# A change to a kernel

A Trainium2 kernel in raw Bass. Each change is traced through the code before it is run; then its result is given, and at the end why.

## The inputs

From the reference program:

~~~python
kernel_name = 'mk_dlrm_tower_d1_rec_r8_f7dd68'
~~~

The reference program's inputs, by name, type and shape:

~~~text
dense_ctx: float32 [2048, 16]
ids: int32 [2048, 26]
tbl_0: float32 [12500, 32]
tbl_1: float32 [1000, 32]
tbl_2: float32 [1250, 32]
tbl_3: float32 [125000, 32]
tbl_4: float32 [1250, 32]
tbl_5: float32 [12500, 32]
tbl_6: float32 [125000, 32]
tbl_7: float32 [125000, 32]
tbl_8: float32 [12500, 32]
tbl_9: float32 [1000, 32]
tbl_10: float32 [12500, 32]
tbl_11: float32 [1000, 32]
tbl_12: float32 [1000, 32]
tbl_13: float32 [12500, 32]
tbl_14: float32 [1000, 32]
tbl_15: float32 [125000, 32]
tbl_16: float32 [125000, 32]
tbl_17: float32 [1000, 32]
tbl_18: float32 [1250, 32]
tbl_19: float32 [12500, 32]
tbl_20: float32 [12500, 32]
tbl_21: float32 [1000, 32]
tbl_22: float32 [1000, 32]
tbl_23: float32 [1250, 32]
tbl_24: float32 [1250, 32]
tbl_25: float32 [125000, 32]
W_top1: float32 [272, 512]
b_top1: float32 [512]
W_top2: float32 [512, 256]
b_top2: float32 [256]
W_top3: float32 [256, 1]
L0_rec_W1: float32 [128, 26, 26]
L0_rec_b1: float32 [128]
L0_rec_W2: float32 [128, 128, 26]
L0_rec_b2: float32 [128]
~~~

## The kernel

This version passes the check below. Lines that stand in the diff are not repeated here, as marked.

~~~python
import concourse.bass as bass
from concourse import mybir
from contextlib import ExitStack
FIELDS = 26
EMB = 32
# ... lines 6 to 12 stand in the diff
VARS = FIELDS + 1
ONE = HALF
VW0 = HALF + 1
def tri(n):
    return n * (n + 1) // 2
def tri_row(n, a):
    return a * n - a * (a - 1) // 2
U_T1 = 0
U_T2 = U_T1 + tri(B1)
U_11 = U_T2 + tri(B2)
U_X = U_11 + 1
U_1U = U_X + B1 * B2
U_ROWS = U_1U + HALF
W_X = 0
W_GAP = W_X + B1 * B2
W_T1 = 64
W_T2 = W_T1 + tri(B1)
W_ROWS = W_T2 + tri(B2)
COL_W = U_ROWS
COL_X = COL_W + W_ROWS
COLS = COL_X + HALF * HALF
X_PER = P // HALF
KINDS = {"u": (U_ROWS, 0, 1 + HALF), "w": (W_ROWS, 1 + HALF, 1 + HALF), "i": (W_ROWS, 2 + 2 * HALF, HALF),
         "x0": (X_PER * HALF, 2 + 3 * HALF, 1), "x1": ((HALF - X_PER) * HALF, 3 + 3 * HALF, 1)}
M_TILES = 4 + 3 * HALF
PER_BANK = 512 // (VARS * QUADS)
BANKS = EMB // PER_BANK
FILLS = 2 * BANKS
def dlrm_tower(nc, dense_t, ids, tables, w_top1, b_top1, w_top2, b_top2, w_top3, w1, b1, w2, b2, y):
    fp32 = mybir.dt.float32
    i32 = mybir.dt.int32
    ALU = mybir.AluOpType
    ACT = mybir.ActivationFunctionType
# ... lines 46 to 57 stand in the diff
            return ctx.enter_context(nc.sbuf_tensor(name, shape, dt))
        def ps(name, shape):
            return ctx.enter_context(nc.psum_tensor(name, shape, fp32))
# ... lines 61 to 74 stand in the diff
        b2_sb = sb("b2_sb", [P, 1])
        b2_k = sb("b2_k", [P, 1])
        ident = sb("ident", [P, P])
        wt1 = sb("wt1", [P, 2, m1 * P])
        wt1_dense = sb("wt1_dense", [n_dense, m1 * P])
        wt2 = sb("wt2", [P, m1, m2 * P])
        wt3 = sb("wt3", [P, m2])
        bt1 = sb("bt1", [P, m1])
        bt2 = sb("bt2", [P, m2])
        dense_sb = sb("dense_sb", [n_dense, rows])
        z_sb = sb("z_sb", [P, 2, rows])
        h1_sb = sb("h1_sb", [P, m1, rows])
        h2_sb = sb("h2_sb", [P, m2, rows])
        y_sb = sb("y_sb", [1, rows])
        bank = [ps(f"bank{i}", [P, 512]) for i in range(RING)]
# ... lines 90 to 95 stand in the diff
        mlp_loaded = sem("mlp_loaded")
        dense_loaded = sem("dense_loaded")
        consts_set = sem("consts_set")
        ident_zeroed = sem("ident_zeroed")
        ident_set = sem("ident_set")
        w1_diag_set = sem("w1_diag_set")
        w1_summed = sem("w1_summed")
        v_filled = sem("v_filled")
        v_copied = sem("v_copied")
        v_added = sem("v_added")
        v_folded = sem("v_folded")
        wt_filled = sem("wt_filled")
        wt_copied = sem("wt_copied")
# ... lines 109 to 115 stand in the diff
        bank_filled = sem("bank_filled")
        bank_emptied = sem("bank_emptied")
        cross_moved = sem("cross_moved")
        z_filled = sem("z_filled")
        z_copied = sem("z_copied")
        h1_filled = sem("h1_filled")
        h1_ready = sem("h1_ready")
        h2_filled = sem("h2_filled")
        h2_ready = sem("h2_ready")
        y_filled = sem("y_filled")
# ... lines 126 to 132 stand in the diff
            "w": [v[:, u, COL_W:COL_X] for u in range(HALF)] + [w1_pairs[:, COL_W:COL_X]],
            "i": [v[:, i, COL_X:COL_X + W_ROWS] for i in range(HALF)],
            "x0": [w1_pairs[:, COL_X:COL_X + X_PER * HALF]],
            "x1": [w1_pairs[:, COL_X + X_PER * HALF:COLS]],
        }
        lots = []
        for kind, sources in turns.items():
            size, first, _ = KINDS[kind]
            lots += [(size, first + k, sources[k:k + 4]) for k in range(0, len(sources), 4)]
        TRIANGLES = ((U_T1, B1, 0), (U_T2, B2, B1), (COL_W + W_T1, B1, HALF), (COL_W + W_T2, B2, HALF + B1))
        block = ctx.enter_context(nc.Block())
        @block.sync
        def _(sp):
            sp.dma_start(ids_all[:, :, :], ids).then_inc(ids_loaded, 16)
            sp.dma_start(w1_sb[:, :, :], w1).then_inc(w1_loaded, 16)
            sp.dma_start(w1_pairs[:, U_11:U_11 + 1], b1).then_inc(w1_loaded, 16)
            sp.dma_start(w2_sb[:, :, :], w2).then_inc(w2_loaded, 16)
            sp.dma_start(b2_sb[:, :], b2).then_inc(w2_loaded, 16)
            sp.dma_start(wt1[:, :, :], w_top1[0:2 * HC, :].rearrange("(k p) m -> p k m", p=P)).then_inc(mlp_loaded, 16)
            sp.dma_start(wt1_dense[:, :], w_top1[2 * HC:2 * HC + n_dense, :]).then_inc(mlp_loaded, 16)
            sp.dma_start(wt2[:, :, :], w_top2.rearrange("(k p) m -> p k m", p=P)).then_inc(mlp_loaded, 16)
# ... lines 154 to 186 stand in the diff
                        gath[s][:, f, :], None, tables[f],
                        bass.IndirectOffsetOnAxis(idx[s][:, f:f + 1], 0)).then_inc(gathered[s], 16)
            nc.gpsimd.memset(ident[:, :], 0.0).then_inc(ident_zeroed, 1)
            pool.wait_ge(ident_zeroed, 1)
# ... lines 191 to 201 stand in the diff
            for first, size, field in TRIANGLES:
                for a in range(size):
                    col = first + tri_row(size, a)
                    last = nc.scalar.copy(w1_pairs[:, col:col + 1], w1_sb[:, field + a, field + a:field + a + 1])
            last.then_inc(w1_diag_set, 1)
            act.wait_ge(w2_loaded, 32)
            nc.scalar.mul(b2_k[:, :], b2_sb[:, :], float(EMB)).then_inc(b2_scaled, 1)
# ... lines 209 to 226 stand in the diff
                    size, first, count = KINDS["w" if i else "u"]
                    own = slice(0, ONE + 1) if i else slice(ONE, VARS)
                    inner = slice(VW0, VARS) if i else slice(0, ONE)
                    part = slice(W_T1, W_ROWS) if i else slice(0, W_T1)
# ... lines 231 to 283 stand in the diff
            for first, pf in ((U_X, 0), (COL_W + W_X, HALF)):
                qf = pf + B1
                nc.vector.tensor_tensor(
                    w1_pairs[:, first:first + B1 * B2].rearrange("p (a b) -> p a b", b=B2),
                    w1_sb[:, pf:qf, qf:qf + B2],
                    w1_sb[:, qf:qf + B2, pf:qf].rearrange("p b a -> p a b"), ALU.add)
            nc.vector.tensor_tensor(
                w1_pairs[:, COL_X:].rearrange("p (w u) -> p w u", u=HALF), w1_sb[:, HALF:, 0:HALF],
                w1_sb[:, 0:HALF, HALF:].rearrange("p u w -> p w u"), ALU.add)
            for first, size, field in TRIANGLES:
                for a in range(size - 1):
                    col = first + tri_row(size, a) + 1
                    f = field + a
                    last = nc.vector.tensor_tensor(
                        w1_pairs[:, col:col + size - 1 - a], w1_sb[:, f, f + 1:field + size],
                        w1_sb[:, f + 1:field + size, f], ALU.add)
            last.then_inc(w1_summed, 1)
            def fold():
                cross = v[:, :, COL_X:].rearrange("p j (w u) -> p j w u", u=HALF)
                x_u = v[:, :, U_X:U_1U].rearrange("p j (a b) -> p j a b", b=B2)
                x_w = v[:, :, COL_W + W_X:COL_W + W_GAP].rearrange("p j (a b) -> p j a b", b=B2)
                first, second = [], []
                for t1, t2, f, x, across in ((U_T1, U_T2, 0, x_u, cross),
                                             (COL_W + W_T1, COL_W + W_T2, HALF, x_w,
                                              cross.rearrange("p j w u -> p j u w"))):
                    g = HALF - f
                    others = slice(g, g + HALF)
                    for t, n, lo in ((t1, B1, 0), (t2, B2, B1)):
                        for a in range(n):
                            at = t + tri_row(n, a)
                            first.append((v[:, others, at:at + n - a], across[:, f + lo + a, :, lo + a:lo + n]))
                            if a + 1 < n:
                                second.append((v[:, others, at + 1:at + n - a],
                                               across[:, f + lo + a + 1:f + lo + n, :, lo + a].rearrange(
                                                   "p b o -> p o b")))
                    first.append((x[:, others, :, :], across[:, f + B1:f + HALF, :, 0:B1].rearrange(
                        "p b o a -> p o a b")))
                    second.append((x[:, others, :, :], across[:, f:f + B1, :, B1:HALF].rearrange(
                        "p a o b -> p o a b")))
                    for a in range(B1):
                        at = t1 + tri_row(B1, a)
                        outer = slice(f + B1, f + HALF)
                        first.append((v[:, outer, at:at + B1 - a],
                                      x[:, f + a:f + B1, a, :].rearrange("p m b -> p b m")))
                        if a + 1 < B1:
                            second.append((v[:, outer, at + 1:at + B1 - a],
                                           x[:, f + a, a + 1:, :].rearrange("p m b -> p b m")))
                    for b in range(B2):
                        at = t2 + tri_row(B2, b)
                        outer = slice(f, f + B1)
                        first.append((v[:, outer, at:at + B2 - b],
                                      x[:, f + B1 + b:f + HALF, :, b].rearrange("p m a -> p a m")))
                        if b + 1 < B2:
                            second.append((v[:, outer, at + 1:at + B2 - b], x[:, f + B1 + b, :, b + 1:]))
                dve.wait_ge(v_copied, FIELDS)
                for kept, left in first:
                    last = nc.vector.tensor_tensor(kept, kept, left, ALU.add)
                last.then_inc(v_added, 1)
                dve.wait_ge(v_added, 1)
                for kept, left in second:
                    last = nc.vector.tensor_tensor(kept, kept, left, ALU.add)
                last.then_inc(v_added, 1)
                dve.wait_ge(v_added, 2)
                inner = v[:, 0:HALF, COL_X:COL_X + W_ROWS]
# ... lines 348 to 356 stand in the diff
                dve.wait_ge(transposed, 2 * (t + 1))
                if free is not None:
                    dve.wait_ge(bank_filled, free)
# ... lines 360 to 391 stand in the diff
            pe.wait_ge(w1_diag_set, 1)
            pe.wait_ge(w1_summed, 1)
            for j in range(FIELDS):
                if j >= RING:
# ... lines 396 to 488 stand in the diff
    from concourse.bass_utils import run_bass_kernel_spmd
    nc = bacc.Bacc("TRN2", target_bir_lowering=False, num_devices=1)
    a = {k: np.asarray(x) for k, x in inputs.items()}
    batch = a["ids"].shape[0]
    ids = a["ids"].reshape(batch // P, EMB, QUADS, FIELDS).transpose(2, 1, 0, 3).reshape(P, batch // P, FIELDS)
    arrays = {"dense_t": a["dense_ctx"].T, "ids": ids}
    for f in range(FIELDS):
        arrays[f"tbl_{f}"] = a[f"tbl_{f}"]
    arrays["w_top1"] = a["W_top1"]
    arrays["b_top1"] = a["b_top1"].reshape(-1, P).T
    arrays["w_top2"] = a["W_top2"]
    arrays["b_top2"] = a["b_top2"].reshape(-1, P).T
    arrays["w_top3"] = a["W_top3"].reshape(-1, P).T
    arrays["w1"] = a["L0_rec_W1"]
    arrays["b1"] = a["L0_rec_b1"].reshape(HC, 1)
    arrays["w2"] = a["L0_rec_W2"].transpose(1, 2, 0)
    arrays["b2"] = a["L0_rec_b2"].reshape(HC, 1)
    arrays = {f"in_{k}": np.ascontiguousarray(x) for k, x in arrays.items()}
    ap = {k[3:]: nc.dram_tensor(k, x.shape, mybir.dt.from_np(x.dtype), kind="ExternalInput").ap()
          for k, x in arrays.items()}
    y = nc.dram_tensor("y", (1, batch), mybir.dt.float32, kind="ExternalOutput").ap()
    dlrm_tower(nc, ap["dense_t"], ap["ids"], [ap[f"tbl_{f}"] for f in range(FIELDS)], ap["w_top1"], ap["b_top1"],
               ap["w_top2"], ap["b_top2"], ap["w_top3"], ap["w1"], ap["b1"], ap["w2"], ap["b2"], y)
    r = run_bass_kernel_spmd(nc, [arrays], core_ids=[0])
    return r.results[0]["y"].reshape(batch, 1)
~~~

## The check

Each version is built for the chip and then run in the instruction-level simulator with its race detector on. The run must end, and the outputs must be finite and agree with the reference within bounds. A version can fail by a data race, a semaphore race, a deadlock, NaN or inf, wrong values, a read of memory that it has not written, or a refusal by the build. The simulator fills memory that was never written with NaN and refuses most reads of bytes that still belong to an earlier tile.

## Change 1, to the kernel above

~~~diff
--- before.py
+++ after.py
@@ -6,7 +6,7 @@
 HC = 128
 P = 128
 QUADS = P // EMB
-PAIRED = 2
+SLOTS = 2
 RING = 4
 HALF = FIELDS // 2
 B1, B2 = 7, HALF - 7
@@ -46,12 +46,11 @@
     batch = dense_t.shape[1]
     n_dense = dense_t.shape[0]
     tiles = batch // P
-    steps = tiles // PAIRED
-    rows = PAIRED * P
+    rows = P
     m1 = w_top1.shape[1] // P
     m2 = w_top2.shape[1] // P
-    assert FILLS * PAIRED % RING == 0 and 2 * HC + n_dense == w_top1.shape[0] and m1 % 2 == 0
-    assert M_TILES * rows >= FIELDS * COLS and COLS <= 512
+    assert FILLS % RING == 0 and tiles % SLOTS == 0 and 2 * HC + n_dense == w_top1.shape[0]
+    assert COLS <= 512 and m1 * rows <= 512 and m2 * rows <= 512
     ctx = ExitStack()
     with ctx:
         def sb(name, shape, dt=fp32):
@@ -61,14 +60,17 @@
         def sem(name):
             return ctx.enter_context(nc.semaphore(name))
         ids_all = sb("ids_all", [P, tiles, FIELDS], i32)
-        idx = [sb(f"idx{s}", [P, FIELDS], i32) for s in range(PAIRED)]
-        gath = [sb(f"gath{s}", [P, FIELDS, EMB]) for s in range(PAIRED)]
-        emb_t = [sb(f"emb_t{s}", [P, EMB, VARS]) for s in range(PAIRED)]
-        diag = [sb(f"diag{s}", [P, EMB, VARS, QUADS]) for s in range(PAIRED)]
-        prod = [[sb(f"prod_u{s}", [P, EMB, U_ROWS]), sb(f"prod_w{s}", [P, EMB, W_ROWS])] for s in range(PAIRED)]
+        idx = [sb(f"idx{s}", [P, FIELDS], i32) for s in range(SLOTS)]
+        gath = [sb(f"gath{s}", [P, FIELDS, EMB]) for s in range(SLOTS)]
+        emb_t = [sb(f"emb_t{s}", [P, EMB, VARS]) for s in range(SLOTS)]
+        diag = [sb(f"diag{s}", [P, EMB, VARS, QUADS]) for s in range(SLOTS)]
+        v_space = sb("v_space", [P, FIELDS * COLS])
+        v = v_space[:, :].rearrange("p (j c) -> p j c", c=COLS)
+        prod = [[sb("prod_u0", [P, EMB, U_ROWS])[:, :, :], sb("prod_w0", [P, EMB, W_ROWS])[:, :, :]],
+                [sb("prod_u1", [P, EMB, U_ROWS])[:, :, :],
+                 v_space[:, 0:EMB * W_ROWS].rearrange("p (c x) -> p c x", x=W_ROWS)]]
         mom = sb("mom", [P, M_TILES, rows])
         fold_w = sb("fold_w", [P, M_TILES, HC])
-        v = mom[:, :, :].rearrange("p j b -> p (j b)")[:, 0:FIELDS * COLS].rearrange("p (j c) -> p j c", c=COLS)
         w1_sb = sb("w1_sb", [P, FIELDS, FIELDS])
         w1_pairs = sb("w1_pairs", [P, COLS])
         w2_sb = sb("w2_sb", [P, FIELDS, HC])
@@ -90,6 +92,7 @@
         z_ps = ps("z_ps", [P, 2, rows])
         h1_ps = ps("h1_ps", [P, m1, rows])
         h2_ps = ps("h2_ps", [P, m2, rows])
+        y_ps = ps("y_ps", [1, rows])
         ids_loaded = sem("ids_loaded")
         w1_loaded = sem("w1_loaded")
         w2_loaded = sem("w2_loaded")
@@ -109,7 +112,7 @@
         b2_scaled = sem("b2_scaled")
         idx_staged = sem("idx_staged")
         tile_begun = sem("tile_begun")
-        gathered = [sem(f"gathered{s}") for s in range(PAIRED)]
+        gathered = [sem(f"gathered{s}") for s in range(SLOTS)]
         transposed = sem("transposed")
         diag_ready = sem("diag_ready")
         prod_ready = [sem("prod_u_ready"), sem("prod_w_ready")]
@@ -126,7 +129,7 @@
         y_copied = sem("y_copied")
         y_stored = sem("y_stored")
         W1_LOADS, MLP_LOADS = 2, 6
-        CONSTS = 4 * PAIRED
+        CONSTS = 4 * SLOTS - 1
         PARTS = 2
         turns = {
             "u": [w1_pairs[:, 0:U_ROWS]] + [v[:, HALF + w, 0:U_ROWS] for w in range(HALF)],
@@ -154,33 +157,33 @@
             sp.dma_start(wt3[:, :], w_top3).then_inc(mlp_loaded, 16)
             sp.dma_start(bt1[:, :], b_top1).then_inc(mlp_loaded, 16)
             sp.dma_start(bt2[:, :], b_top2).then_inc(mlp_loaded, 16)
-            def load_dense(n):
-                sp.dma_start(dense_sb[:, :], dense_t[:, bass.ds(n * rows, rows)]).then_inc(dense_loaded, 16)
-            def store_y(n):
-                sp.wait_ge(y_copied, n + 1)
-                sp.dma_start(y[:, bass.ds(n * rows, rows)], y_sb[:, :]).then_inc(y_stored, 16)
-            def move_cross(n):
-                sp.wait_ge(bank_emptied, PARTS * (FILLS * (PAIRED * n + 1) + BANKS))
+            def load_dense(t):
+                sp.dma_start(dense_sb[:, :], dense_t[:, bass.ds(t * rows, rows)]).then_inc(dense_loaded, 16)
+            def store_y(t):
+                sp.wait_ge(y_copied, t + 1)
+                sp.dma_start(y[:, bass.ds(t * rows, rows)], y_sb[:, :]).then_inc(y_stored, 16)
+            def move_cross(t):
+                sp.wait_ge(bank_emptied, PARTS * (FILLS * t + BANKS))
                 for w in range(HALF):
                     kind, at = ("x0", w) if w < X_PER else ("x1", w - X_PER)
                     sp.dma_start(mom[at * HALF:(at + 1) * HALF, KINDS[kind][1], :],
                                  mom[U_1U:U_ROWS, KINDS["u"][1] + 1 + w, :]).then_inc(cross_moved, 16)
             load_dense(0)
             move_cross(0)
-            with sp.Fori(1, steps) as n:
-                sp.wait_ge(h1_filled, m1 * n)
-                load_dense(n)
-                store_y(n - 1)
-                move_cross(n)
-            store_y(steps - 1)
-            sp.wait_ge(y_stored, 16 * steps)
+            with sp.Fori(1, tiles) as t:
+                sp.wait_ge(h1_filled, t)
+                load_dense(t)
+                move_cross(t)
+                store_y(t - 1)
+            store_y(tiles - 1)
+            sp.wait_ge(y_stored, 16 * tiles)
         @block.gpsimd
         def _(pool):
-            def gather(n, s, free):
+            def gather(t, s, free):
                 if free is not None:
                     pool.wait_ge(transposed, free)
-                nc.gpsimd.tensor_copy(idx[s][:, :], ids_all[:, PAIRED * n + s, :]).then_inc(idx_staged, 1)
-                pool.wait_ge(idx_staged, PAIRED * n + s + 1)
+                nc.gpsimd.tensor_copy(idx[s][:, :], ids_all[:, t, :]).then_inc(idx_staged, 1)
+                pool.wait_ge(idx_staged, t + 1)
                 pool.sem_inc(tile_begun, 1)
                 for f in range(FIELDS):
                     nc.gpsimd.indirect_dma_start(
@@ -191,11 +194,11 @@
             nc.gpsimd.affine_select(out=ident[:, :], in_=ident[:, :], compare_op=ALU.not_equal, fill=1.0, base=0,
                                     pattern=[[-1, P]], channel_multiplier=1).then_inc(ident_set, 1)
             pool.wait_ge(ids_loaded, 16)
-            for s in range(PAIRED):
-                gather(0, s, None)
-            with pool.Fori(1, steps) as n:
-                for s in range(PAIRED):
-                    gather(n, s, 2 * (PAIRED * n + s - 1))
+            for s in range(SLOTS):
+                gather(s, s, None)
+            with pool.Fori(1, tiles // SLOTS) as n:
+                for s in range(SLOTS):
+                    gather(SLOTS * n + s, s, 2 * (SLOTS * (n - 1) + s + 1))
         @block.scalar
         def _(act):
             act.wait_ge(w1_loaded, 16 * W1_LOADS)
@@ -209,18 +212,19 @@
             for j in range(FIELDS):
                 act.wait_ge(v_filled, j + 1)
                 nc.scalar.copy(v[:, j, :], bank[j % RING][:, 0:COLS]).then_inc(v_copied, 1)
-            for k, (size, at, sources) in enumerate(lots):
-                act.wait_ge(wt_filled, k + 1)
-                nc.scalar.copy(fold_w[0:size, at:at + len(sources), :],
-                               bank[k % RING][0:size, 0:len(sources) * HC].rearrange(
-                                   "p (j h) -> p j h", h=HC)).then_inc(wt_copied, 1)
+            def copy_fold_w():
+                for k, (size, at, sources) in enumerate(lots):
+                    act.wait_ge(wt_filled, k + 1)
+                    nc.scalar.copy(fold_w[0:size, at:at + len(sources), :],
+                                   bank[k % RING][0:size, 0:len(sources) * HC].rearrange(
+                                       "p (j h) -> p j h", h=HC)).then_inc(wt_copied, 1)
             act.wait_ge(mlp_loaded, 16 * MLP_LOADS)
             act.wait_ge(b2_scaled, 1)
-            def empty_banks(n, s, i):
+            def empty_banks(t, i):
                 for k in range(BANKS):
-                    fill = FILLS * s + BANKS * i + k
-                    act.wait_ge(bank_filled, FILLS * PAIRED * n + fill + 1)
-                    at = s * P + k * PER_BANK * QUADS
+                    fill = BANKS * i + k
+                    act.wait_ge(bank_filled, FILLS * t + fill + 1)
+                    at = k * PER_BANK * QUADS
                     src = bank[fill % RING][:, 0:PER_BANK * VARS * QUADS].rearrange(
                         "p (g j r) -> p j g r", j=VARS, r=QUADS)
                     dst = mom[:, :, at:at + PER_BANK * QUADS].rearrange("p j (g r) -> p j g r", r=QUADS)
@@ -231,53 +235,50 @@
                     _, first_i, count_i = KINDS["i"]
                     nc.scalar.copy(dst[0:size, first:first + count], src[0:size, own]).then_inc(bank_emptied, 1)
                     nc.scalar.copy(dst[part, first_i:first_i + count_i], src[part, inner]).then_inc(bank_emptied, 1)
-            def relu_h1(n):
+            def relu_h1(t):
+                act.wait_ge(h1_filled, t + 1)
                 for m in range(m1):
-                    act.wait_ge(h1_filled, m1 * n + m // 2 * 2 + 2)
-                    nc.scalar.activation(h1_sb[:, m, :], h1_ps[:, m, :], ACT.Relu,
-                                         bias=bt1[:, m:m + 1]).then_inc(h1_ready, 1)
-            def relu_h2(n):
-                act.wait_ge(h2_filled, m2 * (n + 1))
+                    last = nc.scalar.activation(h1_sb[:, m, :], h1_ps[:, m, :], ACT.Relu, bias=bt1[:, m:m + 1])
+                last.then_inc(h1_ready, 1)
+            def relu_h2(t):
+                act.wait_ge(h2_filled, t + 1)
                 for m in range(m2):
-                    nc.scalar.activation(h2_sb[:, m, :], h2_ps[:, m, :], ACT.Relu,
-                                         bias=bt2[:, m:m + 1]).then_inc(h2_ready, 1)
-            def copy_y(n, stored):
-                act.wait_ge(y_filled, n + 1)
+                    last = nc.scalar.activation(h2_sb[:, m, :], h2_ps[:, m, :], ACT.Relu, bias=bt2[:, m:m + 1])
+                last.then_inc(h2_ready, 1)
+            def copy_y(t, stored):
+                act.wait_ge(y_filled, t + 1)
                 if stored is not None:
                     act.wait_ge(y_stored, stored)
-                nc.scalar.copy(y_sb[:, :], h2_ps[0:1, 0, :]).then_inc(y_copied, 1)
-            def copy_z(n):
-                act.wait_ge(z_filled, n + 1)
-                nc.scalar.copy(z_sb[:, 0, :], z_ps[:, 0, :]).then_inc(z_copied, 1)
-                nc.scalar.activation(z_sb[:, 1, :], z_ps[:, 1, :], ACT.Identity,
-                                     bias=b2_k[:, :]).then_inc(z_copied, 1)
-            for s in range(PAIRED):
-                for i in range(2):
-                    empty_banks(0, s, i)
+                nc.scalar.copy(y_sb[:, :], y_ps[:, :]).then_inc(y_copied, 1)
+            def copy_z(t):
+                act.wait_ge(z_filled, t + 1)
+                nc.scalar.copy(z_sb[:, 0, :], z_ps[:, 0, :])
+                nc.scalar.activation(z_sb[:, 1, :], z_ps[:, 1, :], ACT.Identity, bias=b2_k[:, :]).then_inc(z_copied, 1)
+            for i in range(2):
+                empty_banks(0, i)
+            copy_fold_w()
             copy_z(0)
-            def step(n, stored):
-                act.wait_ge(z_filled, n)
-                empty_banks(n, 0, 0)
-                relu_h1(n - 1)
-                empty_banks(n, 0, 1)
-                relu_h2(n - 1)
-                empty_banks(n, 1, 0)
-                copy_y(n - 1, stored)
-                empty_banks(n, 1, 1)
-                copy_z(n)
-            step(1, None)
-            with act.Fori(2, steps) as n:
-                step(n, 16 * (n - 1))
-            relu_h1(steps - 1)
-            relu_h2(steps - 1)
-            copy_y(steps - 1, 16 * (steps - 1))
+            def tile(t, stored):
+                act.wait_ge(z_filled, t)
+                empty_banks(t, 0)
+                relu_h1(t - 1)
+                empty_banks(t, 1)
+                relu_h2(t - 1)
+                copy_y(t - 1, stored)
+                copy_z(t)
+            tile(1, None)
+            with act.Fori(2, tiles) as t:
+                tile(t, 16 * (t - 1))
+            relu_h1(tiles - 1)
+            relu_h2(tiles - 1)
+            copy_y(tiles - 1, 16 * (tiles - 1))
         @block.vector
         def _(dve):
-            for s in range(PAIRED):
+            for s in range(SLOTS):
                 nc.vector.memset(emb_t[s][:, :, ONE:VW0], 1.0).then_inc(consts_set, 1)
                 nc.vector.memset(diag[s][:, :, :, :], 0.0).then_inc(consts_set, 1)
                 nc.vector.memset(prod[s][0][:, :, U_11:U_X], 1.0).then_inc(consts_set, 1)
-                nc.vector.memset(prod[s][1][:, :, W_GAP:W_T1], 0.0).then_inc(consts_set, 1)
+            nc.vector.memset(prod[0][1][:, :, W_GAP:W_T1], 0.0).then_inc(consts_set, 1)
             nc.vector.memset(w1_pairs[:, U_1U:U_ROWS], 0.0)
             nc.vector.memset(w1_pairs[:, COL_W + W_GAP:COL_W + W_T1], 0.0)
             dve.wait_ge(w1_loaded, 16 * W1_LOADS)
@@ -348,9 +349,8 @@
                 nc.vector.tensor_copy(inner[:, :, 0:U_X], v[:, 0:HALF, 0:U_X])
                 nc.vector.memset(inner[:, :, U_X:W_T1], 0.0)
                 nc.vector.tensor_copy(inner[:, :, W_T1:], v[:, HALF:, COL_W + W_T1:COL_X]).then_inc(v_folded, 1)
-            def tile_in(n, s, free):
-                t = PAIRED * n + s
-                dve.wait_ge(gathered[s], 16 * FIELDS * (n + 1))
+            def tile_in(t, s, turn, free):
+                dve.wait_ge(gathered[s], 16 * FIELDS * (turn + 1))
                 for field, at in ((0, 0), (HALF, VW0)):
                     nc.vector.transpose(emb_t[s][:, :, at:at + HALF].rearrange("p c j -> p j c"),
                                         gath[s][:, field:field + HALF, :]).then_inc(transposed, 1)
@@ -360,32 +360,41 @@
                 for r in range(QUADS):
                     q = slice(EMB * r, EMB * (r + 1))
                     nc.vector.tensor_copy(diag[s][q, :, :, r], emb_t[s][q, :, :]).then_inc(diag_ready, 1)
-            def products(s):
+            def products(s, i, t1, t2, x, at):
                 e = emb_t[s]
-                for i, (t1, t2, x, at) in enumerate(((U_T1, U_T2, U_X, 0), (W_T1, W_T2, W_X, VW0))):
-                    out = prod[s][i]
-                    for t, n, lo in ((t1, B1, at), (t2, B2, at + B1)):
-                        for a in range(n):
-                            col = t + tri_row(n, a)
-                            nc.vector.tensor_tensor(
-                                out[:, :, col:col + n - a], e[:, :, lo + a:lo + a + 1].broadcast_to([P, EMB, n - a]),
-                                e[:, :, lo + a:lo + n], ALU.mult)
-                    last = nc.vector.tensor_tensor(
-                        out[:, :, x:x + B1 * B2].rearrange("p c (a b) -> p c a b", b=B2),
-                        e[:, :, at:at + B1].unsqueeze(3).broadcast_to([P, EMB, B1, B2]),
-                        e[:, :, at + B1:at + HALF].unsqueeze(2).broadcast_to([P, EMB, B1, B2]), ALU.mult)
-                    if i == 0:
-                        last = nc.vector.tensor_copy(out[:, :, U_1U:U_ROWS], e[:, :, 0:HALF])
-                    last.then_inc(prod_ready[i], 1)
+                out = prod[s][i]
+                for t, n, lo in ((t1, B1, at), (t2, B2, at + B1)):
+                    for a in range(n):
+                        col = t + tri_row(n, a)
+                        nc.vector.tensor_tensor(
+                            out[:, :, col:col + n - a], e[:, :, lo + a:lo + a + 1].broadcast_to([P, EMB, n - a]),
+                            e[:, :, lo + a:lo + n], ALU.mult)
+                last = nc.vector.tensor_tensor(
+                    out[:, :, x:x + B1 * B2].rearrange("p c (a b) -> p c a b", b=B2),
+                    e[:, :, at:at + B1].unsqueeze(3).broadcast_to([P, EMB, B1, B2]),
+                    e[:, :, at + B1:at + HALF].unsqueeze(2).broadcast_to([P, EMB, B1, B2]), ALU.mult)
+                if i == 0:
+                    last = nc.vector.tensor_copy(out[:, :, U_1U:U_ROWS], e[:, :, 0:HALF])
+                last.then_inc(prod_ready[i], 1)
+            def products_u(s):
+                products(s, 0, U_T1, U_T2, U_X, 0)
+            def products_w(s):
+                products(s, 1, W_T1, W_T2, W_X, VW0)
             dve.wait_ge(consts_set, CONSTS)
+            tile_in(0, 0, 0, None)
+            products_u(0)
+            products_w(0)
             fold()
-            for s in range(PAIRED):
-                tile_in(0, s, None)
-                products(s)
-            with dve.Fori(1, steps) as n:
-                for s in range(PAIRED):
-                    tile_in(n, s, FILLS * (PAIRED * n + s - 1))
-                    products(s)
+            tile_in(1, 1, 0, None)
+            products_u(1)
+            dve.wait_ge(wt_filled, len(lots))
+            nc.vector.memset(prod[1][1][:, :, W_GAP:W_T1], 0.0)
+            products_w(1)
+            with dve.Fori(1, tiles // SLOTS) as n:
+                for s in range(SLOTS):
+                    tile_in(SLOTS * n + s, s, n, FILLS * (SLOTS * (n - 1) + s + 1))
+                    products_u(s)
+                    products_w(s)
         @block.tensor
         def _(pe):
             pe.wait_ge(w2_loaded, 32)
@@ -396,93 +405,95 @@
                     pe.wait_ge(v_copied, j - RING + 1)
                 nc.tensor.matmul(bank[j % RING][:, 0:COLS], w2_sb[:, j, :], w1_pairs[:, :],
                                  start=True, stop=True).then_inc(v_filled, 1)
-            pe.wait_ge(v_folded, 1)
-            pe.wait_ge(ident_set, 1)
-            for k, (size, _, sources) in enumerate(lots):
-                if k >= RING:
-                    pe.wait_ge(wt_copied, k - RING + 1)
-                for g, src in enumerate(sources):
-                    last = nc.tensor.transpose(bank[k % RING][0:size, g * HC:(g + 1) * HC], src, ident[:, :])
-                last.then_inc(wt_filled, 1)
-            pe.wait_ge(wt_copied, len(lots))
-            pe.wait_ge(mlp_loaded, 16 * MLP_LOADS)
-            def moments(n, s, i, first):
+            def transpose_fold_w():
+                pe.wait_ge(v_folded, 1)
+                pe.wait_ge(ident_set, 1)
+                pe.wait_ge(bank_emptied, PARTS * FILLS)
+                for k, (size, _, sources) in enumerate(lots):
+                    if k >= RING:
+                        pe.wait_ge(wt_copied, k - RING + 1)
+                    for g, src in enumerate(sources):
+                        last = nc.tensor.transpose(bank[k % RING][0:size, g * HC:(g + 1) * HC], src, ident[:, :])
+                    last.then_inc(wt_filled, 1)
+                pe.wait_ge(wt_copied, len(lots))
+            def moments(t, s, i):
+                first = isinstance(t, int) and t == 0
                 size = W_ROWS if i else U_ROWS
                 if i == 0:
-                    pe.wait_ge(diag_ready, QUADS * (PAIRED * n + s + 1))
-                pe.wait_ge(prod_ready[i], PAIRED * n + s + 1)
+                    pe.wait_ge(diag_ready, QUADS * (t + 1))
+                pe.wait_ge(prod_ready[i], t + 1)
                 for k in range(BANKS):
-                    fill = FILLS * s + BANKS * i + k
+                    fill = BANKS * i + k
                     if not (first and fill < RING):
-                        pe.wait_ge(bank_emptied, PARTS * (FILLS * PAIRED * n + fill - RING + 1))
+                        pe.wait_ge(bank_emptied, PARTS * (FILLS * t + fill - RING + 1))
                     for g in range(PER_BANK):
                         at = g * VARS * QUADS
                         last = nc.tensor.matmul(bank[fill % RING][0:size, at:at + VARS * QUADS],
                                                 prod[s][i][:, k * PER_BANK + g, :],
                                                 diag[s][:, k * PER_BANK + g, :, :], start=True, stop=True)
                     last.then_inc(bank_filled, 1)
-            def contract(n, first):
-                if not first:
-                    pe.wait_ge(z_copied, 2 * n)
-                done = FILLS * (PAIRED * n + 1)
-                quadratic = [("u", 0), ("w", HALF), ("x0", 0), ("x1", 0)]
-                cubic = [("u", 1 + w) for w in range(HALF)] + [("w", u) for u in range(HALF)] \
-                    + [("i", f) for f in range(HALF)]
-                for z, terms in ((1, cubic), (0, quadratic)):
-                    for k, (kind, j) in enumerate(terms):
-                        if z == 1 and k == 0:
-                            pe.wait_ge(bank_emptied, PARTS * (done + BANKS))
-                        if z == 1 and k == HALF:
-                            pe.wait_ge(bank_emptied, PARTS * (done + FILLS))
-                        if kind == "x0":
-                            pe.wait_ge(cross_moved, 16 * HALF * (n + 1))
-                        size, at, _ = KINDS[kind]
-                        last = nc.tensor.matmul(z_ps[:, z, :], fold_w[0:size, at + j, :], mom[0:size, at + j, :],
-                                                start=(k == 0), stop=(k == len(terms) - 1))
-                last.then_inc(z_filled, 1)
-            def layer1(n):
-                pe.wait_ge(z_copied, 2 * (n + 1))
-                pe.wait_ge(dense_loaded, 16 * (n + 1))
+            quadratic = [("u", 0), ("w", HALF), ("x0", 0), ("x1", 0)]
+            cubic_u = [("u", 1 + w) for w in range(HALF)]
+            cubic = cubic_u + [("w", u) for u in range(HALF)] + [("i", f) for f in range(HALF)]
+            def contract(z, all_terms, terms):
+                for kind, j in terms:
+                    size, at, _ = KINDS[kind]
+                    last = nc.tensor.matmul(z_ps[:, z, :], fold_w[0:size, at + j, :], mom[0:size, at + j, :],
+                                            start=((kind, j) == all_terms[0]), stop=((kind, j) == all_terms[-1]))
+                return last
+            def contract_u(t):
+                pe.wait_ge(bank_emptied, PARTS * (FILLS * t + BANKS))
+                contract(1, cubic, cubic_u)
+            def contract_rest(t):
+                pe.wait_ge(bank_emptied, PARTS * FILLS * (t + 1))
+                contract(1, cubic, cubic[HALF:])
+                pe.wait_ge(cross_moved, 16 * HALF * (t + 1))
+                contract(0, quadratic, quadratic).then_inc(z_filled, 1)
+            def layer1(t):
+                pe.wait_ge(z_copied, t + 1)
+                pe.wait_ge(dense_loaded, 16 * (t + 1))
                 for m in range(m1):
                     cols = slice(m * P, (m + 1) * P)
                     for k in range(2):
                         nc.tensor.matmul(h1_ps[:, m, :], wt1[:, k, cols], z_sb[:, k, :], start=(k == 0), stop=False)
-                    nc.tensor.matmul(h1_ps[:, m, :], wt1_dense[:, cols], dense_sb[:, :],
-                                     start=False, stop=True).then_inc(h1_filled, 1)
-            def layer2(n, first):
-                pe.wait_ge(h1_ready, m1 * (n + 1))
-                if not first:
-                    pe.wait_ge(y_copied, n)
+                    last = nc.tensor.matmul(h1_ps[:, m, :], wt1_dense[:, cols], dense_sb[:, :], start=False, stop=True)
+                last.then_inc(h1_filled, 1)
+            def layer2(t):
+                pe.wait_ge(h1_ready, t + 1)
                 for m in range(m2):
                     for k in range(m1):
                         last = nc.tensor.matmul(h2_ps[:, m, :], wt2[:, k, m * P:(m + 1) * P], h1_sb[:, k, :],
                                                 start=(k == 0), stop=(k == m1 - 1))
-                    last.then_inc(h2_filled, 1)
-            def layer3(n):
-                pe.wait_ge(h2_ready, m2 * (n + 1))
+                last.then_inc(h2_filled, 1)
+            def layer3(t):
+                pe.wait_ge(h2_ready, t + 1)
+                if not (isinstance(t, int) and t == 0):
+                    pe.wait_ge(y_copied, t)
                 for k in range(m2):
-                    last = nc.tensor.matmul(h2_ps[0:1, 0, :], wt3[:, k:k + 1], h2_sb[:, k, :],
+                    last = nc.tensor.matmul(y_ps[:, :], wt3[:, k:k + 1], h2_sb[:, k, :],
                                             start=(k == 0), stop=(k == m2 - 1))
                 last.then_inc(y_filled, 1)
-            for s in range(PAIRED):
-                for i in range(2):
-                    moments(0, s, i, s == 0)
-            contract(0, True)
-            def step(n, first):
-                moments(n, 0, 0, False)
-                layer1(n - 1)
-                moments(n, 0, 1, False)
-                layer2(n - 1, first)
-                moments(n, 1, 0, False)
-                layer3(n - 1)
-                moments(n, 1, 1, False)
-                contract(n, False)
-            step(1, True)
-            with pe.Fori(2, steps) as n:
-                step(n, False)
-            layer1(steps - 1)
-            layer2(steps - 1, False)
-            layer3(steps - 1)
+            for i in range(2):
+                moments(0, 0, i)
+            transpose_fold_w()
+            contract_u(0)
+            contract_rest(0)
+            pe.wait_ge(mlp_loaded, 16 * MLP_LOADS)
+            def tile(t, s):
+                moments(t, s, 0)
+                layer1(t - 1)
+                moments(t, s, 1)
+                layer2(t - 1)
+                contract_u(t)
+                layer3(t - 1)
+                contract_rest(t)
+            tile(1, 1)
+            with pe.Fori(1, tiles // SLOTS) as n:
+                for s in range(SLOTS):
+                    tile(SLOTS * n + s, s)
+            layer1(tiles - 1)
+            layer2(tiles - 1)
+            layer3(tiles - 1)
 def kernel(**inputs):
     import numpy as np
     import concourse.bacc as bacc
~~~

### Trace

1. Hunks in order, with what each touches.
- Constants: `PAIRED` becomes `SLOTS = 2`.
- Sizes: `rows` falls from 256 to 128; the loop unit is one tile; the asserts are new.
- SBUF: `v` leaves `mom` for its own `v_space`; `prod[1][1]` becomes a view of `v_space`.
- PSUM: `y_ps` is added beside `bank0..3`, `z_ps`, `h1_ps`, `h2_ps`.
- `CONSTS = 4 * SLOTS - 1`.
- Sync: `load_dense`, `store_y`, `move_cross` run per tile (`dense_loaded`, `y_stored`, `cross_moved`).
- Gpsimd: `gather(t, s, free)` has its thresholds on `transposed` written differently, with the same values.
- Scalar: `copy_fold_w` moves behind `empty_banks(0, i)`; `h1_ready`, `h2_ready`, `z_copied` go up once per tile.
- Vector: tile 0's transposes and products precede `fold()`; tile 1's W products wait on `wt_filled`.
- Tensor: tile 0's moments precede `transpose_fold_w()`; `contract` is split; `layer3` writes `y_ps`.

2. Numbers. HALF 13, U_ROWS 105, W_ROWS 113, COLS 387, M_TILES 43, PER_BANK 4, BANKS 8, FILLS 16. `lots` has 4 + 4 + 4 + 1 + 1 = 14 entries.

3. Does SBUF grow? `v_space` adds 26*387*4 = 40248 B. `prod_w1` removes 14464 and the smaller `mom` 22016, so +3768. `z_sb` gives back 1024, `dense_sb` and `y_sb` 512 each, `h1_sb` 512*m1, `h2_sb` 512*m2. Net growth is at most a few hundred bytes, and negative for m1 = 4, m2 = 2. A rough total for that case is about 202 KB against 208 KiB. Closed.

4. PSUM. Four full banks, and four tensors of at most 2 KiB each by `m1 * rows <= 512 and m2 * rows <= 512`: eight banks at most. If the allocator packed them more tightly, could a `start=True` clear an open group? The z=1 group is open between `contract_u(t)` and `contract_rest(t)`, with `layer3` between. The Trainium skill's PSUM page says such a start clears the bits of the whole 2 KiB bank. With declaration order and m1 = 4, m2 = 2, packing puts `y_ps` at 4 KiB past `z_ps`, another bank. With one bank each the question vanishes.

5. Constants on Vector. `consts_set` gets 3 per slot plus the single `prod[0][1]` gap memset, 7, equal to CONSTS = 8 - 1. The gap of `prod[1][1]` is written later by `nc.vector.memset(prod[1][1][:, :, W_GAP:W_T1], 0.0)`, before the `prod_ready` increment at the end of `products_w(1)`.

6. Alias of `prod[1][1]` with `v`: floats 0..3615 of `v_space`, fields 0 to 9. Its writers follow `dve.wait_ge(wt_filled, len(lots))`, which is 14. PE reaches 14 only after the last transpose that reads `v`, and it has itself waited for `v_folded`. Closed by that wait.

7. The prologue on the ring banks. The PE loop over j = 0..25 writes `bank[j % RING]` and waits `pe.wait_ge(v_copied, j - RING + 1)`. At j = 25 this is 22, so fields 0 to 21 are known to be copied out. The last writes are field 22 in bank 2, 23 in bank 3, 24 in bank 0, 25 in bank 1. Their readers are on Scalar: `nc.scalar.copy(v[:, j, :], bank[j % RING][:, 0:COLS]).then_inc(v_copied, 1)`.

8. What follows on PE? `transpose_fold_w` is now only a definition there. The next executed call is `moments(0, 0, 0)`. Its waits are `diag_ready` >= 4 and `prod_ready[0]` >= 1. For k = 0, fill = 0, `first` is true and `fill < RING`, so `pe.wait_ge(bank_emptied, ...)` is skipped. The matmuls then write `bank[0][0:105, 0:432]`. Fills 1, 2, 3 do the same on banks 1, 2, 3.

9. Does anything order Scalar's read of bank 0 (field 24, columns 0:387) before that write? The old order had `pe.wait_ge(v_folded, 1)` and `pe.wait_ge(wt_copied, len(lots))` before moments. Both now come after tile 0's moments.

10. Could the order arrive through Vector? `diag_ready` and `prod_ready[0]` come from `tile_in(0, 0, 0, None)` and `products_u(0)`. Vector's waits before them are `w1_loaded`, `consts_set`, `gathered[0]` and `transposed` (with `free` None). The `dve.wait_ge(v_copied, FIELDS)` stands in `fold()`, called after `products_w(0)`. `w1_diag_set`, awaited by PE earlier, is incremented before Scalar copies any field.

11. Through Gpsimd or Sync? `gather(0, 0, None)` depends on `ids_loaded`, `ident_zeroed`, `idx_staged`. The gathers carry no trace of `v_copied`. No path joins the copies of fields 22 to 25 to PE's fills 0 to 3. Fill 4 waits for `bank_emptied` >= 2, which comes behind all `v` copies in Scalar's order, but that is after fills 0 to 3. So four write-after-read pairs on banks 0 to 3 are unordered. In time the gathers probably make PE late, but 26 DMAs being slow is no ordering. The PSUM page also treats a TensorE write and a ScalarE read in one bank and quadrant as a collision.

12. Remaining prologue, cycle check. PE waits `bank_emptied` >= 32 before the transposes; Scalar supplies it in `empty_banks(0, 0..1)` before `copy_fold_w()`. Vector's `fold()` needs v copies only. Tile 1's U products need no bank, and W products need `wt_filled` 14, supplied by PE with Scalar's `wt_copied`. No cycle. For tile 1, fill 0 waits for 2*(16 - 4 + 1) = 26, already met, and PE has passed `wt_copied` 14.

13. Slot reuse. Gather n = 1, s = 0 waits `transposed` >= 2: tile 0 is read out. Vector's `free` there is 16 fills: tile 0's moments are done. For n = 2, s = 1 the values are 8 and 64, tile 3. Closed.

14. Steady state. `tile(t)` on Scalar waits `z_filled` >= t before rewriting `mom`, so tile t-1's contraction has read it. `h1_ready` >= t+1 comes from the last relu of the tile, and ScalarE is strict FIFO. `layer3(t)` waits `y_copied` >= t for `y_ps`. `z_sb` is rewritten after `z_filled` t+1, which PE reaches after `layer1(t-1)`. Closed.

15. Sync loop. At t, `load_dense(t)` needs `h1_filled` t, `move_cross(t)` needs 2*(16t + 8), then `store_y(t-1)`. Scalar's `copy_y(t-1, 16*(t-1))` needs the store of t-2, issued in the previous trip. PE's `contract_rest(t)` needs the cross move, which sits before the store. No cycle.

16. Weighing. The one fault found is the unguarded reuse of banks 0 to 3 by tile 0's first four fills, missing on every schedule as an ordering and met before anything else. A race detector that follows semaphores should report Scalar's copy of field 22 to 25 against PE's moments matmul. The result would be numerically right if timing is kind, so a pass remains only if the detector judges by overlap in time. The forecast is a data race on a PSUM bank.

Verdict before the run: it fails with a data race (chance of passing: 9 in 100).

### Result

The version failed with a data race.

~~~text
PsumBankConflict: PSUM bank conflict (core 0): PE WRITE(bank0) and the earlier Activation READ(bank0) both use PSUM bank 0, partitions 0-31, and nothing orders them: the earlier instruction is Activation instruction #52 and engine PE is only synchronized with Activation instructions through #49.
Prior Instruction I-573 : ACT TensorCopy wait:S[v_filled]>=25 out=[dt.float32@v_space_set+9288:[[10062, 128], [1, 387]]] in=[dt.float32@bank0_set:[[512, 128], [1, 387]]]  update:S[v_copied]++1
Current Instruction I-1224 :  PE Matmult wait:S[prod_u_ready]>=1 out=[dt.float32@bank0_set:[[512, 105], [1, 108]]] in=[dt.float32@diag0_set:[[3456, 128], [1, 108]], dt.float32@prod_u0_set:[[3360, 128], [1, 105]]] start_tensor_calc=True stop_tensor_calc=True tile_size=(128, 128) tile_position=(0, 0) 
~~~

## Trying a fix

Step 11 found this. Activation #52, I-573, is the field 24 copy that waits for v_filled 25. PE matmul I-1224 is fill 0 of tile 0, and PE is synchronized only through #49, which matches its last v_copied threshold of 22. PE must wait for all 26 copies before the first moments.

~~~diff
--- before.py
+++ after.py
@@ -474,4 +474,5 @@
                                             start=(k == 0), stop=(k == m2 - 1))
                 last.then_inc(y_filled, 1)
+            pe.wait_ge(v_copied, FIELDS)
             for i in range(2):
                 moments(0, 0, i)
~~~

A wait for v_copied 26 puts the copies of fields 22 to 25 before fills 0 to 3, so all four banks are covered. Scalar can finish those copies once PE has issued its 26 prologue matmuls, and they need nothing from the moments, so no cycle arises. No memory is added. The remaining risk is a second fault hidden behind this one, in the moved fold or the loops, but the recount of their waits found none. Chance of passing: 88 in 100.

The patched version passed the check.

The pass confirms that the added order removes the conflict and that nothing hidden behind it fails this check; the patched version was not run on a chip. The wait cures the fault and keeps the whole change. "PE must wait for all 26 copies" is a little strong: fill 0 needs 25, and only fill 1 needs 26. Fill 0 gives up its possible overlap with field 25's copy; waits inside `moments` would also do.

## Why change 1 failed

Before the change, PE passed `pe.wait_ge(v_folded, 1)` ahead of the moments. Vector signals `v_folded` only after `dve.wait_ge(v_copied, FIELDS)`, so that wait covered every `v` copy.

The deciding rule, that two engines using one PSUM bank and quadrant must be ordered, is on the Trainium skill's PSUM page. That page says such an overlap on trn2 raises `PSUM_COLLISION` and spoils the read. The chip is therefore exposed too, although tile 0's 26 gathers probably delay PE past the copies; not run.

The trace in hindsight. The forecast was right, and by the real cause. Steps 7 to 10 decided it and hold.

Step 3's rough total rests on m1 = 4, m2 = 2 and 16 tiles, which follow from the printed input shapes. Step 4 guesses the packing. The result settles step 16's doubt: the detector goes by ordering and not by overlap in time. The patched version's pass is consistent with the closures in steps 12 to 15.

To carry over. When work that reuses PSUM ring banks is moved earlier past a setup phase, list the waits it used to follow. The loop's own lagged wait leaves the last RING readers of the previous use open. Check that each of them is still ordered, by a direct wait or through another engine, before the first fill of its own bank when that fill skips its wait.
